# A change to a kernel

A Trainium2 kernel in raw Bass. Each change is traced through the code before it is run; then its result is given, and at the end why.

## The inputs

The reference program's inputs, by name, type and shape:

~~~text
x: float32 [16, 64, 512]
ctx_4096: float32 [16, 64, 512]
pos_BxS2: int32 [16, 64]
mask_BxSxS2_ik0: int32 [16, 64, 64]
L0_attn_w_attn: float32 [512, 1536]
L0_attn_b_attn: float32 [1536]
L0_attn_w_proj: float32 [512, 512]
L0_attn_b_proj: float32 [512]
L0_xattn_Wq: float32 [512, 4096]
L0_xattn_Wk: float32 [512, 1024]
L0_xattn_Wv: float32 [512, 1024]
L0_xattn_Wo: float32 [4096, 512]
L0_ffn_base_W: float32 [512, 512]
L0_ffn_router_W: float32 [8, 512]
L0_ffn_lora_A: float32 [8, 512, 16]
L0_ffn_lora_B: float32 [8, 16, 512]
L1_attn_wq: float32 [4096, 512]
L1_attn_wk: float32 [1024, 512]
L1_attn_wv: float32 [1024, 512]
L1_attn_wo: float32 [512, 4096]
L1_xattn_Wq: float32 [512, 512]
L1_xattn_bq: float32 [512]
L1_xattn_Wk: float32 [512, 512]
L1_xattn_bk: float32 [512]
L1_ffn_gate_q: int32 [1376, 512]
L1_ffn_gate_scale: float32 [1376]
L1_ffn_gate_A: float32 [512, 32]
L1_ffn_gate_B: float32 [32, 1376]
L1_ffn_up_q: int32 [1376, 512]
L1_ffn_up_scale: float32 [1376]
L1_ffn_up_A: float32 [512, 32]
L1_ffn_up_B: float32 [32, 1376]
L1_ffn_down_q: int32 [512, 1376]
L1_ffn_down_scale: float32 [512]
L1_ffn_down_A: float32 [1376, 32]
L1_ffn_down_B: float32 [32, 512]
~~~

## The kernel

This version passes the check below. Parts that the changes do not touch are left out, as marked.

~~~python
import math
from contextlib import ExitStack
import concourse.bass as bass
import numpy as np
from concourse import mybir
F32 = mybir.dt.float32
F32R = mybir.dt.float32r
I32 = mybir.dt.int32
U32 = mybir.dt.uint32
ALU = mybir.AluOpType
ACT = mybir.ActivationFunctionType
AXX = mybir.AxisListType.X
P = 128
B, S, D = 16, 64, 512
TOK = B * S
NT = TOK // P
KC = D // P
HALF = TOK // 2
NH, HD = 32, 128
# ... lines 20 to 28 left out
OFF = -3.0e38
# ... lines 30 to 32 left out
NRAW = 2
def f32(ap):
    return ap.bitcast(F32)
def build_program(nc, io):
    ctx = ExitStack()
    def sb(stack, name, shape, dt=F32):
        return stack.enter_context(nc.sbuf_tensor("sb_" + name, shape, dt))
    def sem(name):
        return ctx.enter_context(nc.semaphore(name))
    xtok = sb(ctx, "xtok", [P, NT, D])
# ... lines 43 to 48 left out
    bankY = [ctx.enter_context(nc.psum_tensor(f"bankY{i}", [P, 512], F32)) for i in range(2)]
    bankO = ctx.enter_context(nc.psum_tensor("bankO", [P, 2, 512], F32))
    raw_of = {phase: [sem(f"{phase}_raw{i}") for i in range(NRAW)] for phase in "AGCEF"}
    def load_ahead(sp, w_low, blocks, w_raw, sources):
        sp.wait_ge(w_low, blocks)
        for i, (dst, src) in enumerate(sources):
            sp.dma_start(dst, src).then_inc(w_raw[i], 16)
    def group_sources(first):
        return [(raw[i][:], io["w_attn"][first * 10 + i]) for i in range(NRAW)]
    def high_part(dst, src):
        return nc.gpsimd.tensor_tensor(dst, src, zero[0:src.shape[0]].to_broadcast([src.shape[0], src.shape[1]]), ALU.add)
    def product(out, pairs, start=True, stop=True):
        for i, (lhs, rhs) in enumerate(pairs):
            last = nc.tensor.matmul(out, lhs, rhs, start=start and i == 0, stop=stop and i == len(pairs) - 1)
        return last
    def three(lhs, rhs):
        return [(lhs[0], rhs[0]), (lhs[0], rhs[1]), (lhs[1], rhs[0])]
    def window(kt, b, *lead):
        at = S + b * S - (S if b % 2 == 0 else 0)
        return kt[(*lead, slice(at, at + P))]
    ln_stat = sem("ln_stat"); ln_mean = sem("ln_mean"); ln_sqrt = sem("ln_sqrt"); ln_rstd = sem("ln_rstd"); ln_offset = sem("ln_offset")
    ln_norm = sem("ln_norm"); ln_last = sem("ln_last"); ln_tr = sem("ln_tr"); ln_high = sem("ln_high"); ln_low = sem("ln_low"); out_done = sem("out_done")
# ... lines 71 to 75 left out
    ln_banks = [bankT[0], bankT[1], bankA[0], bankA[1], bankY[0], bankY[1], bankT[0], bankT[1]]
    EARLY = range(4)
    def ln_roots(act, n, g):
        first, end = LN_GROUPS[g]
        act.wait_ge(ln_mean, n * NT + end)
        nc.scalar.activation(rstd[:, first:end], moments[:, first:end, 1], ACT.Sqrt, bias=epsilon[:]).then_inc(ln_sqrt, 1)
    def ln_scale(act, n, g):
        act.wait_ge(ln_offset, n * len(LN_GROUPS) + g + 1)
        for t in range(LN_GROUPS[g][0], min(LN_GROUPS[g][1], NT - 1)):
            nc.scalar.activation(xtok[:, t, :], xtok[:, t, :], ACT.Identity, bias=offset[:, t:t + 1], scale=rstd[:, t:t + 1]).then_inc(ln_norm, 1)
# ... lines 86 to 96 left out
    def ln_follow(dve, n, t, early=0):
        nc.vector.bn_stats(stats[:, t, :], xtok[:, t, :]).then_inc(ln_stat, 1)
# ... lines 99 to 107 left out
        if t == NT - 1:
            dve.wait_ge(ln_offset, (n + 1) * len(LN_GROUPS))
            nc.vector.tensor_scalar(xtok[:, t, :], xtok[:, t, :], rstd[:, t:t + 1], offset[:, t:t + 1], ALU.mult, ALU.add).then_inc(ln_last, 1)
    def ln_low_parts(dve, n, tiles=range(NT)):
        for t in tiles:
            dve.wait_ge(ln_high, n * NT + t + 1)
            nc.vector.tensor_tensor(xT[1][:, :, t * P:(t + 1) * P], ln_banks[t][:].rearrange("p (k c) -> p k c", k=KC),
                                    f32(xT[0][:, :, t * P:(t + 1) * P]), ALU.subtract).then_inc(ln_low, 1)
    def ln_high_parts(act, n, tiles=range(NT)):
        for t in tiles:
            act.wait_ge(ln_tr, n * NT + t + 1)
            nc.scalar.activation(xT[0][:, :, t * P:(t + 1) * P],
                                 ln_banks[t][:].rearrange("p (k c) -> p k c", k=KC), ACT.Copy).then_inc(ln_high, 1)
    def ln_tensor(pe, n, tiles=range(4, NT)):
        for t in tiles:
# ... lines 123 to 125 left out
            for k in range(KC):
                done = nc.tensor.transpose(ln_banks[t][:, k * P:(k + 1) * P], xtok[:, t, k * P:(k + 1) * P], ident[:])
            done.then_inc(ln_tr, 1)
    raw_small = [raw[0][:, i * FB:(i + 1) * FB] for i in range(NRAW)]
    def store(sp, n):
        for t in range(NT):
            wait_normalised(sp, n, t)
            sp.dma_start(io["out"][:, t, :], xtok[:, t, :]).then_inc(out_done, 16)
# ... lines 134 to 136 left out
    def softmax_stages(tag):
        return {k: sem(f"{tag}_{k}") for k in ("masked", "max", "sub", "exp", "sum", "inv", "prob")}
    def in_turns(*steps):
        steps = [s for s in steps if s]
        while steps:
            steps = [s for s in steps if next(s, steps) is not steps]
    UNITS = KC * NT
    HEADS = NH // KC
    LAST_CHUNK = UNITS - NT
    AHEAD = 3
# ... lines 147 to 153 stand in the diff
    t_ready = sem("A_tready"); pt_done = sem("A_ptdone"); o_ready = sem("A_oready"); o_done = sem("A_odone")
    e_high = sem("A_ehigh"); e_low = sem("A_elow"); o_high = sem("A_ohigh"); o_low = sem("A_olow")
    y_ready = sem("A_yready"); y_done = sem("A_ydone")
    with ExitStack() as mem:
        with ExitStack() as early:
            table_rows = sb(early, "table_rows", [P, NT, 2 * P])
        wqk = [sb(mem, f"Awqk{i}", [P, 2, KC, P], F32R) for i in range(2)]
        wbig = [sb(mem, f"Awbig{i}", [P, KC, D], F32R) for i in range(2)]
        V = sb(mem, "AV", [P, KC, B, P])
        with ExitStack() as early:
# ... lines 164 to 185 stand in the diff
            if kind == "v":
                return rawv[:, i, :], io["wv"][:, i * D:(i + 1) * D], [w[:, i, :] for w in wbig]
            at = raw[through_raw.index(x) % NRAW]
            if kind == "qk":
                return at[:, 0:D], io["wqk"][i // 2, i % 2], [w[:, i % 2].rearrange("p k n -> p (k n)") for w in wqk]
            if kind == "p":
                return at[:], io["wp"][:, i * BLK:(i + 1) * BLK], [w[:, i * BLK:(i + 1) * BLK] for w in flat(wbig)]
            return at[:], io["ctxT"][:, i, :], [c[:, i, :] for c in cT]
        banks_before = lambda c, i: (NT if c else 0) + 4 * c + i
        v_blocks = lambda rows, j: V[rows].rearrange("p c b (m j d) -> p (c b m) j d", j=2, d=A_HD)[:, :, j, :]
# ... lines 196 to 199 left out
        with nc.Block() as block:
            @block.sync
            def _(sp):
                def load(x):
                    at, src, _ = place(x)
                    if x[0] == "v":
                        sp.dma_start(at, src).then_inc(v_raw[x[1]], 16)
                        return
                    m = through_raw.index(x)
                    if m >= NRAW:
                        sp.wait_ge(w_low, order.index(through_raw[m - NRAW]) + 1)
                    sp.dma_start(at, src).then_inc(w_raw[m % NRAW], 16)
                def features(k):
                    sp.dma_start(rawx[:, k, :], io["xT"][:, k, :]).then_inc(in_xT[k], 16)
                load(("qk", 0))
                features(0)
                load(("qk", 1))
                features(1)
                for dst, name in ((bqk, "bqk"), (own, "own")):
                    sp.dma_start(dst[:], io[name]).then_inc(first, 16)
                features(2)
                features(3)
                for k in range(KC):
# ... lines 223 to 229 stand in the diff
                    load(x)
                load_ahead(sp, w_low, len(order), raw_of["G"], group_sources(0))
            @block.gpsimd
            def _(pool):
# ... lines 234 to 240 stand in the diff
                        pool.wait_ge(v_raw[i], 16)
                    else:
                        m = through_raw.index(x)
# ... lines 244 to 251 stand in the diff
                    if x == ("qk", 1):
                        for z in qz:
                            nc.gpsimd.memset(z[:], 0.0).then_inc(zeroed, 1)
                    if x == ("v", KC - 1):
                        pool.wait_ge(zeroed, 4)
# ... lines 257 to 262 stand in the diff
                    nc.gpsimd.indirect_dma_start(out=table_rows[:, t, :], out_offset=None, in_=io["rope"],
                                                 in_offset=bass.IndirectOffsetOnAxis(ap=row[:, t:t + 1], axis=0)).then_inc(gathered, 16)
            @block.tensor
            def _(pe):
                for k in range(KC):
                    pe.wait_ge(in_low, k + 1)
                    for i in range(4):
                        if k == 0 and i < 2:
                            pe.wait_ge(w_low, order.index(("qk", i)) + 1)
                        done = product(kqbank[i], three([w[:, i % 2, k, :] for w in wqk], [w[:, k, i // 2 * HALF:(i // 2 + 1) * HALF] for w in xT]), start=k == 0, stop=k == KC - 1)
                        if k == KC - 1:
                            done.then_inc(a_ready, 1)
                def values(t):
                    if t >= 2:
                        v_drained(pe, t - 2)
                    for k in range(KC):
                        if t == 0:
                            pe.wait_ge(w_low, order.index(("v", k)) + 1)
                        done = product(bankT[t % 2][:], three([w[:, k, t * P:(t + 1) * P] for w in xT], [w[:, k, :] for w in wbig]), start=k == 0, stop=k == KC - 1)
                    done.then_inc(a_ready, 1)
                def project(c, i, chunks):
                    a, h = i % 2, i // 2
                    if 0 in chunks:
                        if h == 0:
                            pe.wait_ge(w_low, order.index(("qk", 2 * c + a)) + 1)
# ... lines 288 to 292 left out
                    done = product(bankY[a][:], [x for k in chunks for x in three([w[:, a, k, :] for w in wqk], [w[:, k, cols] for w in xT])],
                                   start=0 in chunks, stop=KC - 1 in chunks)
                    if KC - 1 in chunks:
                        done.then_inc(a_ready, 1)
# ... lines 297 to 307 left out
                def attend(n):
# ... lines 309 to 315 left out
                    if n >= LAST_CHUNK + 2:
                        pe.wait_ge(o_low, n - 1 - LAST_CHUNK)
                    elif n >= 2:
                        pe.wait_ge(o_done, n - 1)
                    pe.wait_ge(pt_done, n + 1)
                    for a in range(2):
                        for e in range(2):
                            for jj in range(2):
                                b, m = 2 * bp_ + e, jj + (0 if a == e else 2)
                                at = (2 * a + jj) * P + e * S
                                done = nc.tensor.matmul(bankO[32 * m:32 * m + 32, n % 2, e * S:(e + 1) * S], V[:, c, b, 32 * m:32 * m + 32],
                                                        pt[n % 2][:, at:at + S], start=True, stop=True)
                    done.then_inc(o_ready, 1)
                def output_early(t):
                    if t == 0:
                        pe.wait_ge(w_low, order.index(("p", 1)) + 1)
                    if t < 2:
                        pe.wait_ge((k_moved, q_done)[t], 6 * KC)
# ... lines 334 to 348 stand in the diff
                        pe.wait_ge(pt_done, n - 1)
                    else:
                        v_drained(pe, NT - 2 + n)
                    for i in range(4):
                        done = nc.tensor.transpose(bankT[n % 2][:, i * P:(i + 1) * P], sc[n % 3][:, 2 * i:2 * i + 2, :].rearrange("p j k -> p (j k)"), ident[:])
                    done.then_inc(t_ready, 1)
                    if n + AHEAD < UNITS:
                        scores(n + AHEAD)
                    if n < LAST_CHUNK:
                        project(n // NT + 1, n % NT // 2, (range(0, 2), range(2, 4))[n % 2])
                    else:
                        output_early(n - LAST_CHUNK)
                        if n > LAST_CHUNK:
                            output_last(n - LAST_CHUNK - 1)
# ... lines 363 to 366 left out
            def _(act):
                for k in range(KC):
                    act.wait_ge(in_xT[k], 16)
                    nc.scalar.activation(xT[0][:, k, :], rawx[:, k, :], ACT.Copy).then_inc(in_high, 1)
                def values(t):
                    act.wait_ge(a_ready, 4 + t + 1)
                    for e in range(2):
                        for j, rows in enumerate((LOW, HIGH)):
                            nc.scalar.activation(V[rows, :, 2 * t + e, :].rearrange("p c (m j d) -> p c m j d", j=2, d=A_HD)[:, :, :, j, :],
                                                 bankT[t % 2][e * S:(e + 1) * S].rearrange("p (c m j d) -> p c m j d", c=KC, j=2, d=A_HD)[:, :, :, j, :],
                                                 ACT.Copy).then_inc(v_late, 1)
                def keys(c, h):
                    act.wait_ge(a_ready, banks_before(c, 2 * h) + 1)
                    if c or h:
                        act.wait_ge(k_done, 4 * (2 * c + h))
                    src = kqbank[0 if c else 2 * h].rearrange("p (r e s) -> p r e s", e=2, s=S)
# ... lines 383 to 388 stand in the diff
                    for j in range(4):
                        nc.scalar.activation(kd[h][:, :, j, :], kt[:].rearrange("p r e s -> p (r e) s"), ACT.Copy, scale=own[:, j:j + 1]).then_inc(k_done, 1)
                def queries(c, h):
                    act.wait_ge(a_ready, banks_before(c, 2 * h + 1) + 1)
                    if c:
                        act.wait_ge(s_ready, NT * (c - 1) + KC * (h + 1))
                    src = kqbank[1 if c else 2 * h + 1].rearrange("p (r e s) -> p r e s", e=2, s=S)
                    nc.scalar.activation(qz[h][LOW, :, 0:4:3, :], src[LOW], ACT.Identity, bias=bqk[LOW, 0, c:c + 1]).then_inc(q_done, 1)
                    for e in range(2):
                        nc.scalar.activation(qz[h][HIGH, :, 2 - e, :], src[HIGH, :, e, :], ACT.Identity, bias=bqk[HIGH, 0, c:c + 1]).then_inc(q_done, 1)
                def exp(n):
                    act.wait_ge(st["sub"], n + 1)
                    tile = sc[n % 3][:].rearrange("p j k -> p (j k)")
                    nc.scalar.activation(tile, tile, ACT.Exp).then_inc(st["exp"], 1)
                def move(n):
                    c, t = n // NT, n % NT
                    act.wait_ge(o_ready, n + 1)
                    src = bankO[:, n % 2, 0:P]
# ... lines 407 to 427 stand in the diff
                for t in range(5, NT):
                    values(t)
                for n in range(UNITS):
                    act.wait_ge(t_ready, n + 1)
                    if n >= 2:
                        act.wait_ge(o_ready, n - 1)
                    nc.scalar.activation(pt[n % 2][:], bankT[n % 2][:], ACT.Copy).then_inc(pt_done, 1)
                    if n:
# ... lines 436 to 448 stand in the diff
            def _(dve):
                nc.vector.memset(v_blocks(LOW, 1), 0.0).then_inc(v_zero, 1)
                for k in range(KC):
                    dve.wait_ge(in_high, k + 1)
                    nc.vector.tensor_tensor(xT[1][:, k, :], rawx[:, k, :], f32(xT[0][:, k, :]), ALU.subtract).then_inc(in_low, 1)
                def values(t):
                    dve.wait_ge(a_ready, 4 + t + 1)
                    for e in range(2):
                        for j, rows in enumerate((LOW, HIGH)):
                            nc.vector.tensor_copy(V[rows, :, 2 * t + e, :].rearrange("p c (m j d) -> p c m j d", j=2, d=A_HD)[:, :, :, j, :],
                                                  bankT[t % 2][e * S:(e + 1) * S].rearrange("p (c m j d) -> p c m j d", c=KC, j=2, d=A_HD)[:, :, :, j, :]).then_inc(v_early, 1)
                def front(n):
                    s3 = sc[n % 3][:]
                    dve.wait_ge(s_ready, n + 1)
                    if n >= 3:
                        dve.wait_ge(t_ready, n - 2)
                    nc.vector.scalar_tensor_tensor(s3.rearrange("p j k -> p (j k)"), bankA[n % 2][:], 1.0 / A_HD, alibi[:, n // NT, :], ALU.mult, ALU.add).then_inc(st["masked"], 1)
                    yield
                    dve.wait_ge(st["masked"], n + 1)
                    nc.vector.tensor_reduce(mx[:, n % 2, :], s3, AXX, ALU.max).then_inc(st["max"], 1)
                    yield
                    dve.wait_ge(st["max"], n + 1)
                    nc.vector.tensor_tensor(s3, s3, mx[:, n % 2, :].unsqueeze(2).to_broadcast([P, HEADS, S]), ALU.subtract).then_inc(st["sub"], 1)
                def back(n):
                    s3 = sc[n % 3][:]
                    dve.wait_ge(st["exp"], n + 1)
                    nc.vector.tensor_reduce(sm[:, n % 2, :], s3, AXX, ALU.add).then_inc(st["sum"], 1)
                    yield
                    dve.wait_ge(st["sum"], n + 1)
                    nc.vector.reciprocal(ri[:, n % 2, :], sm[:, n % 2, :]).then_inc(st["inv"], 1)
                    yield
                    dve.wait_ge(st["inv"], n + 1)
# ... lines 481 to 514 stand in the diff
                        residual(n - LAST_CHUNK - 1)
                low_last(NT - 1)
                residual(NT - 2)
                residual(NT - 1)
    SLOTS = 2 * NT
    KEYS_AT = SLOTS - 3
    VALUES_AT = {10: 4, 12: 5, 14: 6, 15: 7}
    def slot_banks(u, final):
        banks = []
        if u + 2 < SLOTS or not final:
            banks.append(("S", u + 2))
        if u in VALUES_AT and not final:
            banks.append(("V", VALUES_AT[u]))
# ... lines 528 to 534 left out
    START = [("V", n) for n in range(4)] + [("K", n) for n in range(4)] + [("Q", n) for n in range(4)] + [("Q", 4), ("S", 0), ("S", 1), ("Q", 5)]
    TURN = [x for u in range(SLOTS) for x in slot_banks(u, False)]
    LAST = [x for u in range(SLOTS) for x in slot_banks(u, True)]
    only_qk = lambda order: [x for x in order if x[0] in "QK"]
# ... lines 539 to 543 left out
    class Part:
        def __init__(self, it, order, blocks):
            started = order is not START
            self.it, self.order, self.blocks, self.final = it, order, blocks, order is LAST
# ... lines 548 to 550 left out
        def bank(self, x):
            return self.banks + (self.order.index(x) if x in self.order else -1)
        def qk(self, x):
            return self.qks + (only_qk(self.order).index(x) if x in self.order else -1)
        def buffer(self, x):
            return (self.order.index(x) if x in self.order else -1) % 2
        def swap(self, x):
            return (only_qk(self.order).index(x) if x in self.order else -1) % 2
        def block(self, name):
            return self.weights + self.blocks.index(name) + 1
# ... lines 561 to 563 left out
    group_names = ("w_high", "w_low", "padded", "a_ready", "swapped", "roped", "turned", "qk_done", "v_done",
                   "t_ready", "pt_done", "o_ready", "o_high", "o_low", "wo_used", "y_ready", "y_done")
    group_sems = [raw_of["G"], softmax_stages("G")] + [sem("G_" + name) for name in group_names]
    tabled = sem("G_tabled"); flipped = sem("G_flipped"); bounded = sem("G_bounded"); in_bound = sem("G_inbound")
    def grouped_attention(tag, norm, first, source, rope, following):
        w_raw, st, w_high, w_low, padded, a_ready, swapped, roped, turned, qk_done, v_done, \
            t_ready, pt_done, o_ready, o_high, o_low, wo_used, y_ready, y_done = group_sems
        final = first + NPAIR - 1
        with ExitStack() as mem:
# ... lines 573 to 581 left out
            V = sb(mem, f"{tag}V", [P, NT, 2 * HD])
            sc = [sb(mem, f"{tag}sc{i}", [P, 2, 2, S]) for i in range(4)]
# ... lines 584 to 595 left out
            dst = {"k": [w[:].rearrange("p h k n -> p (h k n)") for w in wk], "v": [w[:].rearrange("p k n -> p (k n)") for w in wv]}
            for i, (q, o) in enumerate(zip(halves(wq, "p h k n -> p (h k n)"), halves(wo, "p h n -> p (h n)"))):
                dst[f"q{i}"] = dst[f"q{i + 2}"] = q
                dst[f"o{i}"] = dst[f"o{i + 2}"] = o
# ... lines 600 to 604 left out
            with nc.Block() as block:
                @block.sync
                def _(sp):
                    if rope:
                        sp.dma_start(mask[:], io["mask"]).then_inc(in_bound, 16)
                    else:
                        sp.dma_start(bound[:], io["causal"]).then_inc(in_bound, 16)
                    def load(part):
                        for n in range(len(part.blocks)):
                            at = part.weights + n
                            if part.order is START and n < NRAW:
                                continue
                            sp.wait_ge(w_low, at - 1)
                            src = io["w_attn"][at] if part.order is not TURN else io["w_attn"][bass.ds(at, 1)].rearrange("a p c -> p (a c)")
                            sp.dma_start(raw[n % 2][:], src).then_inc(w_raw[n % 2], 16)
# ... lines 620 to 622 left out
                def _(pool):
                    part = Part(first, START, START_BLOCKS)
                    for n, name in enumerate(START_BLOCKS):
                        pool.wait_ge(w_raw[n % 2], (part.weights + n - n % 2) * 8 + 16)
                        high_part(dst[name][0], raw[n % 2][:]).then_inc(w_high, 1)
                        pool.wait_ge(w_high, part.weights + n + 1)
                        nc.gpsimd.tensor_tensor(dst[name][1], raw[n % 2][:], f32(dst[name][0]), ALU.subtract).then_inc(w_low, 1)
# ... lines 630 to 632 left out
                def _(pe):
# ... lines 634 to 643 left out
                    def wait_drained(part, x):
                        kind, n = x
# ... lines 646 to 649 left out
                        else:
                            pe.wait_ge(roped if rope else qk_done, part.qk(x) + 1)
                    def take(part, x):
                        at = part.order.index(x)
                        if at >= 2:
                            wait_drained(part, part.order[at - 2])
                        elif part.order is not START:
                            wait_drained(part, ("Q", 5) if at else ("S", 1))
                            if at == 0:
                                wait_drained(part, ("V", 3))
                        return bankA[part.buffer(x)]
                    def project(part, x):
                        bank, (kind, n) = take(part, x), x
                        if part.order is START and not (rope and kind in "KV"):
                            tiles = {"V": max(2 * n + 2, 4), "K": NT // 2 * (n % 2 + 1), "Q": NT // 2 * (n // 4 + 1), "S": NT // 2}[kind]
# ... lines 665 to 683 left out
                        else:
                            t, j = n % NT, n // NT % 2
                            if n % 4 == 0:
                                needed = ("K", 7) if n == SLOTS else ("Q", n // NT * 8 + (3 if t == 0 else 7))
                                pe.wait_ge(qk_done, part.qk(needed) + 1)
                            for hp in range(2):
                                for b in range(2):
                                    at = (hp * 2 + b) * P
                                    done = nc.tensor.matmul(bank[:, at:at + P], qT[:, 2 * t + b, 2 * hp:2 * hp + 2, :].rearrange("p h q -> p (h q)"),
                                                            window(kt, 2 * t + b, slice(None), j), start=True, stop=True)
                        done.then_inc(a_ready, 1)
                    def output(part, u):
# ... lines 696 to 700 left out
                        if u % NT == NT - 1:
                            product(bankY[u % 2][:], pairs[:len(pairs) // 2], stop=False).then_inc(wo_used, 1)
                            product(bankY[u % 2][:], pairs[len(pairs) // 2:], start=False).then_inc(y_ready, 1)
                        else:
                            product(bankY[u % 2][:], pairs).then_inc(y_ready, 1)
                    def start(part):
                        if rope:
                            pe.wait_ge(gathered, 16 * NT)
# ... lines 709 to 747 left out
                def half_of(x):
                    kind, n = x
# ... lines 750 to 754 left out
                def _(act):
# ... lines 756 to 758 left out
                    def queries_or_keys(part, x):
                        act.wait_ge(a_ready, part.bank(x) + 1)
                        if rope:
                            if part.order is not START or only_qk(START).index(x) >= 2:
                                act.wait_ge(qk_done, part.qk(x) - 1)
                            for i in range(2):
                                nc.scalar.activation(sw[part.swap(x)][64 * i:64 * i + 64, :], bankA[part.buffer(x)][64 - 64 * i:P - 64 * i, :], ACT.Copy).then_inc(swapped, 1)
                        else:
                            nc.scalar.activation(half_of(x)[0], bankA[part.buffer(x)][:].rearrange("p (b s) -> p b s", s=S), ACT.Copy).then_inc(qk_done, 1)
                    def values(part, n):
                        act.wait_ge(a_ready, part.bank(("V", n)) + 1)
                        i = n % 4 * 2
                        nc.scalar.activation(V[:, i:i + 2, :].rearrange("p t n -> p (t n)"), bankA[part.buffer(("V", n))][:], ACT.Copy).then_inc(v_done, 1)
# ... lines 772 to 775 left out
                    def weights_high(part, name):
                        if name not in part.blocks:
                            return
                        n = part.blocks.index(name)
                        if name in ("o0", "o2"):
                            act.wait_ge(wo_used, part.it * 2 + (1 if name == "o0" else 2))
                        elif name in ("o1", "o3"):
                            act.wait_ge(y_done, part.it * SLOTS + (2 if name == "o1" else NT + 2))
                        else:
                            used = {"q0": ("Q", 5), "q1": ("Q", 7), "k": ("Q", 5), "v": ("Q", 5), "q2": ("Q", 13), "q3": ("Q", 15)}[name]
                            act.wait_ge(a_ready, part.bank(used) + 1)
                        act.wait_ge(w_raw[n % 2], (part.weights + n - n % 2) * 8 + 16)
                        nc.scalar.activation(dst[name][0], raw[n % 2][:], ACT.Copy).then_inc(w_high, 1)
# ... lines 789 to 798 left out
                    def turn(part):
                        for u in range(SLOTS):
# ... lines 801 to 807 left out
                            nc.scalar.activation(pt[u % 2][:], bankT[u % 2][:, 0:GROUP * S], ACT.Copy).then_inc(pt_done, 1)
# ... lines 809 to 815 left out
                            nc.scalar.activation(oT[u % 2][0][:].rearrange("p h b q -> p b h q"),
                                                 bankO[:, :, 0:GROUP * S].rearrange("p b (h q) -> p b h q", h=GROUP), ACT.Copy).then_inc(o_high, 1)
# ... lines 818 to 831 left out
                def _(dve):
# ... lines 833 to 837 left out
                    if rope:
                        def to_table(*tiles):
                            for t in tiles:
                                dve.wait_ge(flipped, t + 1)
                                nc.vector.tensor_copy(table[:, :, t * P:(t + 1) * P], bankO[:, t % 2, 0:2 * P].rearrange("p (a c) -> p a c", a=2)).then_inc(tabled, 1)
# ... lines 843 to 848 left out
                        nc.vector.tensor_tensor(bound[:], bound[:], hidden[:], ALU.add).then_inc(bounded, 1)
# ... lines 850 to 852 left out
                    def rotate(part, *banks):
                        for x in banks:
                            to, h = half_of(x)
                            half, b = slice(h * HALF, (h + 1) * HALF), sw[part.swap(x)]
                            dve.wait_ge(swapped, part.qk(x) * 2 + 2)
# ... lines 858 to 861 left out
                            dve.wait_ge(roped, part.qk(x) + 1)
                            dve.wait_ge(turned, part.qk(x) + 1)
                            nc.vector.tensor_tensor(to, to, b[:].rearrange("p (b s) -> p b s", s=S), ALU.add).then_inc(qk_done, 1)
                            yield
                    def front(part, u):
                        s3 = sc[u % 4][:].rearrange("p a b k -> p a (b k)")
                        s4 = sc[u % 4][:].rearrange("p a b k -> p (a b) k")
                        dve.wait_ge(a_ready, part.bank(("S", u)) + 1)
                        nc.vector.tensor_tensor(s3, bankA[part.buffer(("S", u))][:].rearrange("p (a c) -> p a c", a=2)[:, :, S:S + P],
                                                bound_of(u).unsqueeze(1).to_broadcast([P, 2, P]), ALU.min).then_inc(st["masked"], 1)
# ... lines 872 to 876 left out
                        nc.vector.tensor_tensor(s4, s4, mx[:, u % 2, :].unsqueeze(2).to_broadcast([P, 4, S]), ALU.subtract).then_inc(st["sub"], 1)
                    def back(part, u):
                        s4 = sc[u % 4][:].rearrange("p a b k -> p (a b) k")
                        dve.wait_ge(st["exp"], part.unit(u) + 1)
                        nc.vector.tensor_reduce(sm[:, u % 2, :], s4, AXX, ALU.add).then_inc(st["sum"], 1)
# ... lines 882 to 886 left out
                        nc.vector.tensor_tensor(s4, s4, ri[:, u % 2, :].unsqueeze(2).to_broadcast([P, 4, S]), ALU.mult).then_inc(st["prob"], 1)
                    def residual(part, u):
                        t = u % NT
                        dve.wait_ge(y_ready, part.unit(u) + 1)
                        nc.vector.tensor_tensor(xtok[:, t, :], xtok[:, t, :], bankY[u % 2][:], ALU.add).then_inc(y_done, 1)
# ... lines 892 to 894 left out
                    def weights_low(part, name):
                        if name not in part.blocks:
                            return
                        n = part.blocks.index(name)
                        dve.wait_ge(w_high, part.weights + n + 1)
                        nc.vector.tensor_tensor(dst[name][1], raw[n % 2][:], f32(dst[name][0]), ALU.subtract).then_inc(w_low, 1)
# ... lines 901 to 907 left out
                    def turn(part):
                        for u in range(SLOTS):
# ... lines 910 to 918 left out
                            dve.wait_ge(o_high, part.unit(u) + 1)
                            nc.vector.tensor_tensor(oT[u % 2][1][:].rearrange("p h b q -> p b h q"), bankO[:, :, 0:GROUP * S].rearrange("p b (h q) -> p b h q", h=GROUP),
                                                    f32(oT[u % 2][0][:]).rearrange("p h b q -> p b h q"), ALU.subtract).then_inc(o_low, 1)
# ... lines 922 to 939 left out
    def split_block(pool, n, rows, cols, dst, raw, w_raw, w_high, w_low):
        src = raw[n % NRAW][0:rows, 0:cols]
# ... lines 942 to 945 left out
    w_raw = raw_of["C"]; w_high = sem("C_whigh"); w_low = sem("C_wlow")
    small = sem("C_small"); a_ready = sem("C_aready"); a_done = sem("C_adone"); route = sem("C_route"); route_exp = sem("C_rexp")
    t_ready = sem("C_tready"); m_high = sem("C_mhigh"); m_low = sem("C_mlow"); y_ready = sem("C_yready"); y_done = sem("C_ydone")
    ER = EXPERTS * RANK
    with ExitStack() as mem:
# ... lines 951 to 963 left out
        with nc.Block() as block:
            @block.sync
            def _(sp):
# ... lines 967 to 970 left out
            def _(pool):
# ... lines 972 to 974 left out
            def _(pe):
# ... lines 976 to 1010 left out
            def _(act):
# ... lines 1012 to 1023 left out
            def add(dve, t):
# ... lines 1025 to 1029 left out
            def _(dve):
# ... lines 1031 to 1066 left out
    w_raw = raw_of["E"]; w_high = sem("E_whigh"); w_low = sem("E_wlow")
    small = sem("E_small"); a_ready = sem("E_aready"); q_done = sem("E_qdone"); s_ready = sem("E_sready"); st = softmax_stages("E")
    t_ready = sem("E_tready"); p_high = sem("E_phigh"); p_low = sem("E_plow"); y_ready = sem("E_yready"); y_done = sem("E_ydone")
    with ExitStack() as mem:
        w2 = [[sb(mem, f"Ew{a}{i}", [P, KC, KC, P], F32R) for i in range(2)] for a in range(2)]
        ft = [sb(mem, f"Eft{i}", [P, NT, D], F32R) for i in range(2)]
        qk = [sb(mem, f"Eqk{a}", [P, KC, TOK]) for a in range(2)]
        bias = sb(mem, "Ebias", [P, 2, KC]); same = sb(mem, "Esame", [P, P])
        sc = [sb(mem, f"Esc{i}", [P, 2, P]) for i in range(4)]
# ... lines 1076 to 1083 left out
        with nc.Block() as block:
            @block.sync
            def _(sp):
# ... lines 1087 to 1091 left out
            def _(pool):
# ... lines 1093 to 1095 left out
            def _(pe):
# ... lines 1097 to 1155 left out
            def _(act):
# ... lines 1157 to 1187 left out
            def _(dve):
# ... lines 1189 to 1229 left out
    w_raw = raw_of["F"]; w_high = sem("F_whigh"); w_low = sem("F_wlow")
    small = sem("F_small"); lr_ready = sem("F_lrready"); lr_high = sem("F_lrhigh"); lr_low = sem("F_lrlow")
    gu_ready = sem("F_guready"); scaled = sem("F_scaled"); g_sum = sem("F_gsum"); u_sum = sem("F_usum"); act_done = sem("F_act")
    d_moved = sem("F_dmoved"); d_sum = sem("F_dsum"); h_done = sem("F_h"); h_high = sem("F_hhigh"); h_low = sem("F_hlow"); d_ready = sem("F_dready")
    y_ready = sem("F_yready"); y_scaled = sem("F_yscaled"); y_sum = sem("F_ysum"); y_done = sem("F_ydone")
    NU = NI * 2
    with ExitStack() as mem:
# ... lines 1237 to 1262 left out
        with nc.Block() as block:
            @block.sync
            def _(sp):
# ... lines 1266 to 1270 left out
            def _(pool):
                for n, (_, rows, cols, kind, dst, i) in enumerate(blocks):
                    src = raw_small[n % 2][0:rows, 0:cols]
# ... lines 1274 to 1295 left out
            def _(pe):
# ... lines 1297 to 1339 left out
            def _(act):
# ... lines 1341 to 1373 left out
            def _(dve):
# ... lines 1375 to 1414 left out
def layouts(i):
# ... lines 1416 to 1433 left out
    bias = np.where(rel[None] <= 0, slopes[:, None, None] * rel[None].astype(np.float32), np.float32(OFF)).astype(np.float32)
# ... lines 1435 to 1488 left out
def kernel(**inputs):
# ... lines 1490 to 1493 left out
    io = {k: nc.dram_tensor("in_" + k, v.shape, mybir.dt.from_np(v.dtype), kind="ExternalInput").ap() for k, v in arrays.items()}
    io["out"] = nc.dram_tensor("out_dram", (P, NT, D), F32, kind="ExternalOutput").ap()
# ... lines 1496 to 1498 left out
~~~

## The check

Each version is built for the chip and then run in the instruction-level simulator with its race detector on. The run must end, and the outputs must be finite and agree with the reference within bounds. A version can fail by a data race, a semaphore race, a deadlock, NaN or inf, wrong values, a read of memory that it has not written, or a refusal by the build. The simulator fills memory that was never written with NaN and refuses most reads of bytes that still belong to an earlier tile.

## Change 1, to the kernel above

~~~diff
--- before.py
+++ after.py
@@ -147,7 +147,7 @@
     v_raw = [sem(f"A_vraw{k}") for k in range(KC)]; w_raw = raw_of["A"]
     w_high = sem("A_whigh"); w_low = sem("A_wlow"); zeroed = sem("A_zeroed"); v_zero = sem("A_vzero")
     in_xT = [sem(f"A_inxT{k}") for k in range(KC)]; in_high = sem("A_inhigh"); in_low = sem("A_inlow"); in_tok = sem("A_intok")
-    clamped = sem("A_clamped"); gathered = sem("A_gathered"); small = sem("A_small"); pbias = sem("A_pbias")
+    clamped = sem("A_clamped"); gathered = sem("A_gathered"); small = sem("A_small"); pbias = sem("A_pbias"); pones = sem("A_pones")
     a_ready = sem("A_aready"); v_early = sem("A_vearly"); v_late = sem("A_vlate"); first = sem("A_first")
     k_moved = sem("A_kmoved"); k_done = sem("A_kdone"); q_done = sem("A_qdone")
     s_ready = sem("A_sready"); st = softmax_stages("A")
@@ -164,22 +164,24 @@
             rawx = sb(early, "rawx", [P, KC, TOK])
             rawv = sb(early, "rawv", [P, KC, D])
         kd = [sb(mem, f"Akd{h}", [P, NT, 4, S]) for h in range(2)]
-        oS = [[sb(mem, f"AoS{i}{p}", [P, KC, P], F32R) for p in range(2)] for i in range(2)]
+        oS = [[sb(mem, f"AoS{i}{p}", [P, KC, P], F32R) for p in range(2)] for i in range(3)]
         qz = [sb(mem, f"Aqz{h}", [P, KC, 4, S]) for h in range(2)]
         kt = sb(mem, "Akt", [P, KC, 2, S])
         first_o = sb(mem, "AfirstO", [P, NT, P])
         alibi = sb(mem, "Aalibi", [P, KC, D])
-        bqk = sb(mem, "Abqk", [P, 2, KC]); bv = sb(mem, "Abv", [P, KC]); bp = sb(mem, "Abp", [P, D])
+        bqk = sb(mem, "Abqk", [P, 2, KC]); bv = sb(mem, "Abv", [P, KC]); ones = sb(mem, "Aones", [96, P], F32R); bp = sb(mem, "Abp", [96, D], F32R)
         pos = sb(mem, "Apos", [P, NT], I32); row = sb(mem, "Arow", [P, NT], U32)
         own = sb(mem, "Aown", [P, 4])
         sc = [sb(mem, f"Asc{i}", [P, HEADS, S]) for i in range(3)]
+        bpr = sc[2][:].rearrange("p j k -> p (j k)")
         pt = [sb(mem, f"Apt{i}", [P, D]) for i in range(2)]
         mx = sb(mem, "Amx", [P, 2, HEADS]); sm = sb(mem, "Asm", [P, 2, HEADS]); ri = sb(mem, "Ari", [P, 2, HEADS])
         kqbank = [bankY[0][:], bankY[1][:], bankO[:, 0, :], bankO[:, 1, :]]
         LOW, HIGH = slice(0, S), slice(S, P)
         flat = lambda ws: [w[:].rearrange("p k n -> p (k n)") for w in ws]
         order = [("qk", 0), ("qk", 1)] + [("v", k) for k in range(KC)] + [("c", 0), ("c", 1), ("qk", 2), ("qk", 3), ("c", 2), ("p", 0), ("p", 1)]
-        order += [("qk", i) for i in range(4, 2 * KC)] + [("c", 3)]
+        order += [("qk", 4), ("qk", 5), ("c", 3), ("qk", 6), ("qk", 7)]
+        IN_LOOP = {1: ("p", 0), 4: ("p", 1), 5: ("qk", 4), 8: ("qk", 5), 9: ("c", 3), 13: ("qk", 6), 16: ("qk", 7)}
         through_raw = [x for x in order if x[0] != "v"]
         def place(x):
             kind, i = x
@@ -223,7 +225,8 @@
                     load(("v", k))
                 for dst, name in ((bv, "bv"), (alibi, "alibi"), (ident, "ident"), (pos, "pos")):
                     sp.dma_start(dst[:], io[name]).then_inc(small, 16)
-                sp.dma_start(bp[:], io["bp"].to_broadcast([P, D])).then_inc(small, 16)
+                for r in (0, 32):
+                    sp.dma_start(bpr[r:r + 1], io["bp"]).then_inc(small, 16)
                 load(("c", 0))
                 sp.dma_start(xtok[:], io["x_tok"]).then_inc(in_tok, 16)
                 for x in through_raw[3:]:
@@ -234,7 +237,7 @@
                 nc.gpsimd.memset(zero[:], 0.0).then_inc(zeroed, 1)
                 nc.gpsimd.memset(epsilon[:], EPS).then_inc(zeroed, 1)
                 pool.wait_ge(zeroed, 2)
-                for n, x in enumerate(order):
+                for n, x in enumerate(order[:order.index(IN_LOOP[1])]):
                     kind, i = x
                     at, _, dst = place(x)
                     if kind == "v":
@@ -244,8 +247,6 @@
                         pool.wait_ge(w_raw[m % NRAW], 16 * (m // NRAW + 1))
                     if kind == "qk" and i >= 2:
                         pool.wait_ge(a_ready, banks_before(i // 2 - 1, 3 + i % 2))
-                    elif kind == "p" and i == 0:
-                        pool.wait_ge(a_ready, 4 + NT)
                     high_part(dst[0], at).then_inc(w_high, 1)
                     pool.wait_ge(w_high, n + 1)
                     nc.gpsimd.tensor_tensor(dst[1], at, f32(dst[0]), ALU.subtract).then_inc(w_low, 1)
@@ -257,6 +258,10 @@
                         pool.wait_ge(w_low, n + 1)
                         nc.gpsimd.memset(v_blocks(HIGH, 0), 0.0).then_inc(v_zero, 1)
                         pool.wait_ge(v_zero, 2)
+                        nc.gpsimd.memset(f32(ones[:]), 1.0).then_inc(pones, 1)
+                        pool.wait_ge(pones, 1)
+                        nc.gpsimd.memset(f32(bp[:]), 0.0).then_inc(pones, 1)
+                        pool.wait_ge(pones, 2)
                 pool.wait_ge(clamped, 1)
                 pool.wait_ge(a_ready, banks_before(KC, 0))
                 for t in range(NT):
@@ -334,15 +339,18 @@
                     else:
                         pe.wait_ge(y_done, t - 1)
                     pe.wait_ge(e_low, 2 * (t + 1))
-                    product(bankY[t % 2][:], [x for k in range(KC - 1) for x in three([w[:, k, :] for w in oS[t % 2]], [w[:, k, :] for w in wbig])], stop=False)
+                    if t == 0:
+                        pe.wait_ge(pbias, 3)
+                    product(bankY[t % 2][:], [(ones[:], bp[:])], stop=False)
+                    product(bankY[t % 2][:], [x for k in range(KC - 1) for x in three([w[:, k, :] for w in oS[t % 3]], [w[:, k, :] for w in wbig])], start=False, stop=False)
                 def output_last(t):
                     pe.wait_ge(o_low, t + 1)
-                    product(bankY[t % 2][:], three([w[:, KC - 1, :] for w in oS[t % 2]], [w[:, KC - 1, :] for w in wbig]), start=False).then_inc(y_ready, 1)
+                    product(bankY[t % 2][:], three([w[:, KC - 1, :] for w in oS[t % 3]], [w[:, KC - 1, :] for w in wbig]), start=False).then_inc(y_ready, 1)
                 for t in range(NT):
                     values(t)
                     if 3 <= t < 3 + AHEAD:
                         scores(t - 3)
-                pe.wait_ge(small, 80)
+                pe.wait_ge(small, 96)
                 for n in range(UNITS):
                     pe.wait_ge(st["prob"], n + 1)
                     if n >= 2:
@@ -383,6 +391,7 @@
                     nc.scalar.activation(kt[LOW], src[LOW], ACT.Identity, bias=bqk[LOW, 1, c:c + 1]).then_inc(k_moved, 1)
                     for e in range(2):
                         nc.scalar.activation(kt[HIGH, :, e, :], src[HIGH, :, 1 - e, :], ACT.Identity, bias=bqk[HIGH, 1, c:c + 1]).then_inc(k_moved, 1)
+                def keys_by_head(c, h):
                     act.wait_ge(k_moved, 3 * (2 * c + h + 1))
                     if c:
                         act.wait_ge(s_ready, NT * (c - 1) + KC * (h + 1))
@@ -407,21 +416,36 @@
                     if n < LAST_CHUNK:
                         nc.scalar.activation(V[:, c - 1, t, :] if c else first_o[:, t, :], src, ACT.Identity, bias=bv[:, c:c + 1]).then_inc(o_done, 1)
                     else:
-                        if t >= 2:
-                            act.wait_ge(y_ready, t - 1)
-                        nc.scalar.activation(oS[t % 2][0][:, c, :], src, ACT.Identity, bias=bv[:, c:c + 1]).then_inc(o_high, 1)
+                        if t >= 3:
+                            act.wait_ge(y_ready, t - 2)
+                        nc.scalar.activation(oS[t % 3][0][:, c, :], src, ACT.Identity, bias=bv[:, c:c + 1]).then_inc(o_high, 1)
                 def split_early(t):
-                    if t >= 2:
-                        act.wait_ge(y_ready, t - 1)
+                    if t >= 3:
+                        act.wait_ge(y_ready, t - 2)
                     act.wait_ge(o_done, LAST_CHUNK - NT + t + 1)
-                    nc.scalar.activation(oS[t % 2][0][:, 0, :], first_o[:, t, :], ACT.Copy).then_inc(e_high, 1)
-                    nc.scalar.activation(oS[t % 2][0][:, 1:KC - 1, :], V[:, 0:KC - 2, t, :], ACT.Copy).then_inc(e_high, 1)
+                    nc.scalar.activation(oS[t % 3][0][:, 0, :], first_o[:, t, :], ACT.Copy).then_inc(e_high, 1)
+                    nc.scalar.activation(oS[t % 3][0][:, 1:KC - 1, :], V[:, 0:KC - 2, t, :], ACT.Copy).then_inc(e_high, 1)
+                def weights_high(x):
+                    kind, i = x
+                    at, _, dst = place(x)
+                    m = through_raw.index(x)
+                    act.wait_ge(w_low, order.index(x))
+                    act.wait_ge(w_raw[m % NRAW], 16 * (m // NRAW + 1))
+                    if kind == "qk":
+                        act.wait_ge(a_ready, banks_before(i // 2 - 1, 3 + i % 2))
+                    elif kind == "p" and i == 0:
+                        act.wait_ge(a_ready, 4 + NT)
+                    nc.scalar.activation(dst[0], at, ACT.Copy).then_inc(w_high, 1)
                 act.wait_ge(first, 32)
                 act.wait_ge(zeroed, 4)
                 for h in range(2):
                     keys(0, h)
+                    keys_by_head(0, h)
                     queries(0, h)
-                act.wait_ge(small, 80)
+                act.wait_ge(small, 96)
+                act.wait_ge(pones, 2)
+                for r in (0, 32):
+                    nc.scalar.activation(bp[r:r + 1, :], bpr[r:r + 1, :], ACT.Copy).then_inc(pbias, 1)
                 exp(0)
                 values(4)
                 exp(1)
@@ -436,13 +460,17 @@
                         move(n - 1)
                     if n == UNITS - 2:
                         ln_roots(act, 0, 0)
+                    if n >= LAST_CHUNK - 1 and n - LAST_CHUNK + 1 < NT:
+                        split_early(n - LAST_CHUNK + 1)
                     if n + 2 < UNITS:
                         exp(n + 2)
+                    if n in IN_LOOP:
+                        weights_high(IN_LOOP[n])
                     if n % 2 == 0 and 2 <= n <= LAST_CHUNK:
                         c, i = (n - 2) // NT + 1, (n - 2) % NT // 2
                         (queries if i % 2 else keys)(c, i // 2)
-                    if n >= LAST_CHUNK - 1 and n - LAST_CHUNK + 1 < NT:
-                        split_early(n - LAST_CHUNK + 1)
+                    if n % 4 == 3 and n < LAST_CHUNK:
+                        keys_by_head(n // NT + 1, n % NT // 4)
                 move(UNITS - 1)
                 ln_rest(act, 0)
             @block.vector
@@ -481,34 +509,39 @@
                     nc.vector.tensor_tensor(s3, s3, ri[:, n % 2, :].unsqueeze(2).to_broadcast([P, HEADS, S]), ALU.mult).then_inc(st["prob"], 1)
                 def low_early(t):
                     dve.wait_ge(e_high, 2 * (t + 1))
-                    if t >= 2:
-                        dve.wait_ge(y_ready, t - 1)
-                    nc.vector.tensor_tensor(oS[t % 2][1][:, 0, :], first_o[:, t, :], f32(oS[t % 2][0][:, 0, :]), ALU.subtract).then_inc(e_low, 1)
-                    nc.vector.tensor_tensor(oS[t % 2][1][:, 1:KC - 1, :], V[:, 0:KC - 2, t, :], f32(oS[t % 2][0][:, 1:KC - 1, :]), ALU.subtract).then_inc(e_low, 1)
+                    if t >= 3:
+                        dve.wait_ge(y_ready, t - 2)
+                    nc.vector.tensor_tensor(oS[t % 3][1][:, 0, :], first_o[:, t, :], f32(oS[t % 3][0][:, 0, :]), ALU.subtract).then_inc(e_low, 1)
+                    nc.vector.tensor_tensor(oS[t % 3][1][:, 1:KC - 1, :], V[:, 0:KC - 2, t, :], f32(oS[t % 3][0][:, 1:KC - 1, :]), ALU.subtract).then_inc(e_low, 1)
                 def low_last(t):
                     dve.wait_ge(o_high, t + 1)
-                    nc.vector.scalar_tensor_tensor(oS[t % 2][1][:, KC - 1, :], bankO[:, t % 2, 0:P], bv[:, KC - 1:KC], f32(oS[t % 2][0][:, KC - 1, :]),
+                    nc.vector.scalar_tensor_tensor(oS[t % 3][1][:, KC - 1, :], bankO[:, t % 2, 0:P], bv[:, KC - 1:KC], f32(oS[t % 3][0][:, KC - 1, :]),
                                                    ALU.add, ALU.subtract).then_inc(o_low, 1)
                     dve.wait_ge(o_low, t + 1)
                 def residual(t):
                     dve.wait_ge(y_ready, t + 1)
-                    dve.wait_ge(pbias, t + 1)
                     nc.vector.tensor_tensor(xtok[:, t, :], xtok[:, t, :], bankY[t % 2][:], ALU.add).then_inc(y_done, 1)
                     dve.wait_ge(y_done, t + 1)
                     ln_follow(dve, 0, t)
-                dve.wait_ge(small, 80)
+                dve.wait_ge(small, 96)
                 nc.vector.tensor_scalar(row[:], pos[:], 0, ROPE_ROWS - 1, ALU.max, ALU.min).then_inc(clamped, 1)
                 for t in range(4):
                     values(t)
                 in_turns(front(0))
                 in_turns(front(1), back(0))
+                dve.wait_ge(pbias, 2)
+                nc.vector.tensor_tensor(bp[32:33, :], bpr[32:33, :], f32(bp[32:33, :]), ALU.subtract).then_inc(pbias, 1)
                 dve.wait_ge(in_tok, 16)
-                for t in range(NT):
-                    nc.vector.tensor_tensor(xtok[:, t, :], xtok[:, t, :], bp[:], ALU.add).then_inc(pbias, 1)
+                def weights_low(x):
+                    at, _, dst = place(x)
+                    dve.wait_ge(w_high, order.index(x) + 1)
+                    nc.vector.tensor_tensor(dst[1], at, f32(dst[0]), ALU.subtract).then_inc(w_low, 1)
                 for n in range(UNITS):
                     if n > LAST_CHUNK:
                         low_last(n - LAST_CHUNK - 1)
                     in_turns(front(n + 2) if n + 2 < UNITS else None, back(n + 1) if n + 1 < UNITS else None)
+                    if n - 1 in IN_LOOP:
+                        weights_low(IN_LOOP[n - 1])
                     if n >= LAST_CHUNK - 1 and n - LAST_CHUNK + 1 < NT:
                         low_early(n - LAST_CHUNK + 1)
                     if LAST_CHUNK < n < UNITS - 1:
~~~

### Trace

**Step 1. Hunks in order.**
- Semaphore `pones` is added.
- `oS` goes from 2 to 3 pairs. `ones` [96,128] and `bp` [96,512] become F32R, and `bpr` is a view of `sc[2]`. `order` ends p0, p1, qk4, qk5, c3, qk6, qk7, and `IN_LOOP` maps unit numbers to blocks.
- SP loads the bias into rows 0 and 32 of `bpr`, two increments on `small`.
- Pool splits only blocks before `("p", 0)`; the `p` wait leaves Pool.
- Pool memsets `ones` and `bp`, incrementing `pones`.
- PE adds a `ones`×`bp` product to `bankY`, indexes `oS[t % 3]`, and waits `small` 96.
- ACT: `keys` loses its tail to `keys_by_head`; `move`/`split_early` use `% 3`; `weights_high` is new; the high bias is copied; the loop is reordered.
- DVE: `% 3`, the low bias row, `weights_low`; the `xtok` bias add and its `pbias` wait go.

**Step 2. Do the block counts agree?** Indices: qk0–1 are 0–1, v 2–5, c0 6, c1 7, qk2 8, qk3 9, c2 10, p0 11, p1 12, qk4 13, qk5 14, c3 15, qk6 16, qk7 17. The length is still 18, so `load_ahead` waits for 18. Pool does 0–10. ACT starts block k after `act.wait_ge(w_low, order.index(x))`, and DVE after `w_high` k+1, so increments from Pool, ACT and DVE are chained. Raw slots: p0 has m=7, slot 1, needing 16*(3+1)=64; SP loads it after qk3's low (10). qk7 has m=13, slot 1, needing 112, loaded after c3's low (16). `IN_LOOP` follows `order`. No different increment can meet a wait.

**Step 3. Weight reuse.** p0 waits `a_ready` 12 (4 banks plus 8 values), when `wbig` is last read as V weights; p1 follows through `w_low` 12. qk4 waits banks_before(1,3)=15, qk5 16, qk6 19, qk7 20: each project that read that half is complete. `table_rows` shares bytes with `wqk`; Pool's gather waits banks_before(4,0)=24, when every project has ended. Where `cT` lives is left out, but c3 carried no reuse wait in the old code either; its new place is only a little earlier in block order.

**Step 4. Can the in-loop blocks deadlock?** First: ACT n=1 runs exp(3), then p0. DVE does p0's low at n=2 after front(4) and back(3), which need scores(4) from PE n=1 and exp(3), both already issued. ACT n=4 then gets `w_low` 12.
ACT n=5 (qk4) needs `w_low` 13, from DVE n=5 after front(7) (PE n=4) and back(6) (exp(6), ACT n=4). It also needs `a_ready` 15 from PE n=5's project(1,2). That follows scores(8), which needs the chunk-1 keys from ACT n=3 and queries from ACT n=4. Nothing there needs ACT n=5 beyond its evacuation, which comes first.
Middle: ACT n=8 (qk5) needs `a_ready` 16 from PE n=7. DVE does it at n=9; PE n=10 project(2,1) waits 15. ACT n=9 (c3) needs that same 15, and DVE n=9 needs exp(10) and the high part of qk5 from ACT n=8.
Last: ACT n=16 (qk7) needs 17 (DVE n=14) and bank 20 (PE n=15). DVE n=17 finishes it for PE n=18. No cycle appears.

**Step 5. The split of `keys`.** keys(1,0) runs at n=2, keys_by_head(1,0) at n=3, (1,1) at n=7, keys(1,1) at n=6 with `k_done` 12, which n=3 supplied. keys(2,0) at n=10 needs 16, from n=7. keys(3,1) at n=22 needs 28, from n=19; the last keys_by_head(3,1) is at n=23 < 24. Its `s_ready` waits are 4 at n=3 (PE n=0) and 8 at n=7 (PE n=4). scores(8) is issued at PE n=5, after both. The waits inside `scores` are left out; the counts reached are unchanged.

**Step 6. Three `oS` pairs.** The second use of a slot is first at t=3, and `y_ready` t-2=1 means output_last(0) has read slot 0. split_early(3) at ACT n=26 needs output_last(0) in PE n=25. That needs low_last(0) in DVE n=25, from move(24) in ACT n=25. output_early(1) before it needs e_low 4 from split_early(1) at n=24, and `q_done` 24 from queries(3,1) at n=24. split_early(7) at n=30 needs 5, from PE n=29. The new position ahead of exp(n+2) blocks nothing. The first two pairs occupy 8 KiB, the size of `rawv`; the third lies past it, so no early raw data is overwritten.

**Step 7. The bias rows.** `small` gets six DMAs, 96, and PE, ACT and DVE now wait for 96. Pool zeroes all 96 rows of `bp` and sets `ones`; `act.wait_ge(pones, 2)` precedes the copies. Pool reaches that point after v3, waiting on no projection, so ACT cannot hang. DVE waits `pbias` 2, then writes row 32 as raw minus high; both inputs start at partition 32, the same quadrant. PE waits `pbias` 3. Every row of both operands is written. The product gives high + low + 94 zero rows, a full 128×512 output in one bank. It carries start, and the following products have `start=False`, so they accumulate. Start partitions 0 and 32 are legal.

**Step 8. `bpr` inside `sc[2]`.** Only front(2) could overwrite it. ACT's reads of both rows are closed by `dve.wait_ge(pbias, 2)`, and the DMAs by `small` 96. The remaining reader is DVE's own subtract, immediately ahead of front(2), whose wait is `s_ready` 3 and not `pbias` 3. Is that a race? It is a write after a read on one in-order queue. The Trainium skill describes VectorE as strict FIFO with a drain between operations; its stale-data warning concerns a read after a write. The reads are therefore taken before front(2) writes. ACT's `k_done` wait before reusing `kt` shows the code is sometimes stricter, so a small doubt stays.

**Step 9. Removed lines and space.** residual no longer waits `pbias`, but its writer of `xtok` is gone too, and `in_tok` is still awaited by DVE. Growth is 4 KiB for `oS` plus 512 bytes for `ones`; the total cannot be formed from the printed lines. Memset through an F32 view of F32R tiles stores 1.0 and 0.0, exact in either type.

**Step 10. Weighing.** No certain fault was found. The riskiest access is front(2) writing `sc[2]` over the staged bias; `dve.wait_ge(pbias, 2)` and DVE queue order close it. If it failed, a reported data race there would come first, then a builder objection to space or F32R. The forecast is a pass.

Verdict before the run: it passes the check (chance of passing: 77 in 100).

### Result

The version failed with a data race.

~~~text
RaceCondition: Single-core race (core 0)
WRITE(sb_Asc2) without proper synchronization with prior op READ(sb_Asc2) which is DVE instruction #32, but this WRITE is only synchronized with DVE instructions through #29.
Prior Instruction I-1794 : DVE TensorTensor wait:S[A_pbias]>=2 out=[dt.float32r@sb_Abp_set+16384:[[512, 1], [1, 512]]] in=[dt.float32@sb_Asc2_set+16384:[[512, 1], [1, 512]], dt.float32@sb_Abp_set+16384:[[512, 1], [1, 512]]] op=AluOpType.subtract  update:S[A_pbias]++1
Current Instruction I-1797 : DVE TensorScalarPtr wait:S[A_sready]>=3 out=[dt.float32@sb_Asc2_set:[[512, 128], [1, 512]]] in=[dt.float32@bankA0_set:[[512, 128], [1, 512]], 0.0625, dt.float32@sb_Aalibi_set:[[2048, 128], [1, 512]]] op0=AluOpType.mult reverse0=False op1=AluOpType.add reverse1=False apply_transpose=False is_tensor_scalar_addr=False is_scalar_tensor_tensor=True is_tensor_tensor_scan=False negate_second_output=False  update:S[A_masked]++1
~~~

## Trying a fix

The prior instruction is the DVE subtract that forms the low bias row: it waits for `A_pbias` 2 and reads row 32 of `sb_Asc2` through `bpr`. The current one is `front(2)`'s `scalar_tensor_tensor`, which waits for `s_ready` 3 and writes `sc[2]`. The read is DVE instruction #32; the write is synchronized only through #29. `front(2)` skips its `t_ready` wait because n is below 3, and `pbias` 2 counts only ACT's two copies, not the subtract. Step 8 named this pair but took in-order issue as enough; the check wants completion. Placing `bpr` in `sc[2]` set the fault off. A repair can make DVE see the subtract's own increment, `pbias` 3, before `front(2)`. Waiting right after the subtract keeps the staging place and leaves `front` alone. No other printed reader of `bpr` lacks such a wait.

~~~diff
--- before.py
+++ after.py
@@ -532,4 +532,5 @@
                 dve.wait_ge(pbias, 2)
                 nc.vector.tensor_tensor(bp[32:33, :], bpr[32:33, :], f32(bp[32:33, :]), ALU.subtract).then_inc(pbias, 1)
+                dve.wait_ge(pbias, 3)
                 dve.wait_ge(in_tok, 16)
                 def weights_low(x):
~~~

ACT's two copies and the DVE subtract bring `pbias` to exactly 3, so the new wait ends and covers every read of the staged bias before `front(2)` writes. It adds no deadlock, since all three increments come from work issued earlier, and it takes no space. The remaining risk is a second fault later in the run, in the in-loop weight splits, the moved `c3` block or the third `oS` pair, which the early stop may have hidden. A pass is likelier. Chance of passing: 82 in 100.

The patched version passed the check.

The run confirms that the missing order was completion of the DVE subtract; the patched version was not run on a chip. The wait cures the fault. It holds back no other Vector work, because `front(2)` is the next Vector instruction after the subtract. The staging in `sc[2]` and the rest of the change stay. The same wait could stand in `front` for n = 2.

## Why change 1 failed

The rule comes from the message: a DVE write is ordered after an earlier DVE read only if a wait or an explicit drain shows that read complete; queue order does not count. Before the change the bias was staged in its own `bp` tile, which no later printed instruction overwrote, and `sc[2]` had no reader ahead of `front(2)`, so no such wait was needed.

On trn2 probably only the checker objects. By the Trainium skill's model of held Vector instructions, the subtract leaves its last SBUF read and write in quadrant 1. `front(2)` reads `alibi` and writes `sc[2]` from quadrant 0, so it starts only after the subtract finishes. This was not run on a chip.

The trace in hindsight. Step 8 found the exact pair, asked "Is that a race?", and closed it with "The reads are therefore taken before front(2) writes". That turned queue order into completion order. The strict-FIFO and drain statements it leaned on give no completion guarantee: the Trainium skill calls the drain a start-to-start gap and says an instruction that is not held starts earlier.

The printed code showed the stricter practice. In `keys`, `act.wait_ge(k_done, 4 * (2 * c + h))` makes ACT wait for its own reads of `kt` before rewriting it: the same write after read on one engine. Step 8 noticed this but left it as "a small doubt". It also overlooked the quadrant-hold model, the firmer argument for the chip, which still gives the checker no semaphore.

Step 10 repeated the error by naming "DVE queue order" as the closure, though it ranked this pair as the first risk. The block, bank and `k_done` counts of steps 2, 4 and 5 hold, and the patched version ran to the end on them.

To carry over. When a change stages data in a buffer that a later instruction on the same engine overwrites, check that a wait or an explicit drain ahead of the overwriting instruction shows the last read complete. The wait may stand earlier in the queue, as in the patch, and may count the last reader's own increment or one that comes only after that read is complete; under this race detector queue order alone does not serve between two Vector instructions.
